# A change to a kernel

A Trainium2 kernel in raw Bass. Each change is traced through the code before it is run; then its result is given, and at the end why.

## The inputs

From the reference program:

~~~python
kernel_name = 'mk_flamingo_gated_d2_seqx_r8_f5a1db'
~~~

The reference program's inputs, by name, type and shape:

~~~text
x: float32 [2, 256, 512]
ctx_4096: float32 [2, 512, 512]
mask_SxS2_bk0: bool [256, 512]
g_xattn: float32 [2]
g_ffn: float32 [2]
L0_xattn_x1_scale: float32 [1]
L0_xattn_x1_zp: float32 [1]
L0_xattn_x2_scale: float32 [1]
L0_xattn_x2_zp: float32 [1]
L0_ffn_W_base: float32 [512, 512]
L0_ffn_b_base: float32 [512]
L0_ffn_enc0: float32 [32, 512]
L0_ffn_enc1: float32 [8, 512]
L0_ffn_coefs0: float32 [3, 512, 32]
L0_ffn_coefs1: float32 [3, 512, 8]
L0_ffn_mask0: bool [3, 512, 32]
L0_ffn_mask1: bool [3, 512, 8]
L1_xattn_w_q: float32 [512, 512]
L1_xattn_w_k: float32 [128, 512]
L1_xattn_w_v: float32 [128, 512]
L1_xattn_w_out: float32 [512, 512]
L1_ffn_w_gate: float32 [1376, 512]
L1_ffn_w_up: float32 [1376, 512]
L1_ffn_w_down: float32 [512, 1376]
~~~

## The kernel

This version passes the check below. Parts that the changes do not touch are left out, as marked.

~~~python
from contextlib import ExitStack
import numpy as np
import concourse.bass as bass
from concourse import mybir
P = 128
B, SQ, SK, D = 2, 256, 512, 512
NT = B * SQ // P
KT = D // P
# ... lines 9 to 25 stand in the diff
HIDE = -(2.0 ** 127)
EPS = 1e-5
# ... lines 28 to 39 stand in the diff
    ("load_adapters",), ("ln0", 0, 1), ("load_x", 1), ("load_x", 2), ("ln0", 0, 2), ("vones",), ("ln0", 0, 3),
    ("ln0", 0, 4), ("cquant", 0), ("csum", 0), ("ln0", 0, 5), ("xstats", 1), ("ln0q", 0), ("load_dft", 0),
    ("load_enc",), ("q1T", 0), ("warm", 0, 4, 10), ("xstats", 2), ("load_dft", 1), ("xstats", 3), ("load_wT", 1),
    ("load_wT", 3), ("load_bias",), ("load_wT", 2), ("adapters",), ("ln0", 1, 1), ("ln0", 1, 2), ("load_wkv",),
    ("ln0", 1, 3), ("ln0", 1, 4), ("ln0", 1, 5), ("ln0q", 1), ("r", 0), ("p", 0), ("vt",), ("pick",),
    ("load_ctxT", 0), ("ln0r", 1), ("we",), ("load_mask",), ("ln1", 0, 0), ("load_ctxT", 3), ("k", 1, 0),
# ... lines 46 to 52 stand in the diff
    ("ln1", 1, 1), ("hT", 0, 2), ("cquant", 1), ("ln1", 1, 2), ("ln1", 1, 3), ("k", 1, 3), ("ln1", 1, 4),
# ... lines 54 to 60 stand in the diff
FILL = {
    1: [("v", 1, 3), ("hT", 1, 2)], 4: [("q", 1, 0)], 6: [("vcopy", 1)],
    7: [("q", 1, 1), ("fternary", 0, 1), ("ksplit", 1), ("fternary", 0, 2), ("q", 1, 2)],
# ... lines 64 to 116 left out
S_BANKS, T_BANKS = 3, 2
KEEP_FROM = 8
# ... lines 119 to 124 stand in the diff
    s = list(PREPARATION)
    steps = 4 * NCHUNK
# ... lines 127 to 148 left out
    kind = use[0]
    other = {"k": "ksplit", "q": "qsplit", "v": "vcopy", "y0": "y0up", "y1": "y1up", "y2": "y2up", "o": "oev"}
    if kind in other:
        return (other[kind],) + use[1:]
    return {"we": ("we",), "g": ("gu",) + use[1:] + (0,), "u": ("hidden",) + use[1:]}.get(kind, use)
def psum_uses(stages):
    at = {stage: n for n, stage in enumerate(stages)}
    where, count, busy_until = {}, [0] * 8, [-1] * 8
# ... lines 157 to 169 left out
    for now, stage in enumerate(stages):
        kind = stage[0]
# ... lines 172 to 189 left out
        elif kind in ("k", "v", "q", "y0", "y1", "y2"):
            if stage[2] == 0:
                take(stage[:2], now, pool)
        elif kind in ("warm", "vt", "csum", "q1T", "r", "p", "hT", "oT", "aT", "f1T", "f2T", "fscale", "qpick", "keepT"):
            take(stage, now, pool)
    return where
def gated_blocks_kernel(nc, x_in, ctx_in, ctxT_in, mask_in, scalars_in, wT_in, bias_in, enc_in, coef_in,
                        cmask_in, dft_in, wqT_in, wkvT_in, woT_in, wg_in, wu_in, wd_in, out):
    SCHEDULE = schedule()
    USE = psum_uses(SCHEDULE)
    ctx = ExitStack()
    with ctx:
        def sb(name, shape, dt):
            return ctx.enter_context(nc.sbuf_tensor(name, shape, dt))
        def sem(name):
            return ctx.enter_context(nc.semaphore(name))
# ... lines 206 to 208 left out
        x = sb("x", [P, NT, D], F32)
        q2 = sb("q2", [P, B, KT, D], BF16)
# ... lines 211 to 222 stand in the diff
        tern = [sb(f"ternary{i}", [P, n], BF16) for i, n in enumerate((KT * FF, KT * FF, FT * D))]
        we_sb = tern[2][:, 0:2 * KT * D].bitcast(F32).rearrange("p (k n) -> p k n", k=KT)
        stage_w = sb("stage_w", [P, FT * D], F32)
        big = sb("big", [P, 4 * ST * 512], F32)
        ctx_n = big[:, 0:B * KT * D].rearrange("p (b k n) -> p b k n", b=B, k=KT)
        ctx_T = big[:, B * KT * D:2 * B * KT * D].rearrange("p (b k n) -> p b k n", b=B, k=KT)
        pt = big[:, :].rearrange("p (g s n) -> p g s n", g=4, s=ST)
# ... lines 230 to 236 stand in the diff
        o_sb = mixed[:, 0:512]
        attn = mixed[:, 512:1024]
# ... lines 239 to 242 left out
        h0 = aT[:, :, :].rearrange("p k n -> p (k n)")
        hq = sb("hq", [P, D], BF16)
        hqT = sb("hqT", [P, KT, P], BF16)
        q1, q1T = hq, hqT
        hqTs = (hqT, hT[:, 0:KT // 2, :].rearrange("p a n -> p (a n)").bitcast(BF16).rearrange("p (k n) -> p k n", k=KT))
        product = sb("product", [P, D], F32)
        hid_qTs = (sb("hid_qT", [P, FT, P], BF16)[:, :, :],
# ... lines 250 to 260 stand in the diff
        coef_rows = coef.rearrange("p k e r -> p k (e r)")
        cmask = early[:, 3 * D:3 * D + KT * NE * RR // 4].bitcast(U8).rearrange("p (k e r) -> p k e r", k=KT, e=NE)
        mask_u8 = early[:, 3 * D + P:3 * D + P + SQ // P * SK // 4].bitcast(U8).rearrange("p (a s) -> p a s", s=SK)
# ... lines 264 to 272 left out
        mx_top = mx[:, :, :, :].rearrange("p c k h -> p (c k h)").bitcast(BF16).rearrange(
            "p (c k h two) -> p c k h two", c=3, k=3, two=2)[:, :, :, :, 1]
        rec = sb("rec", [P, HG, 4], F32)
        fs = sb("fs", [P, 2, 12], F32)
        wsum = sb("wsum", [P, 3, 4], F32)
# ... lines 278 to 285 stand in the diff
        ld_enc = sem("enc_loaded")
# ... lines 287 to 289 left out
        ld_ctx0 = [sem(f"ctx0_loaded{k}") for k in range(KT)]
# ... lines 291 to 301 stand in the diff
        kones_ready = sem("kones_ready")
        pick_step = sem("pick_step")
        pick_ready = sem("pick_ready")
# ... lines 305 to 320 left out
        adapters_ready = sem("adapters_ready")
# ... lines 322 to 331 stand in the diff
        hq_ready = sem("hq_ready")
# ... lines 333 to 341 left out
        pool_step = sem("pool_step")
# ... lines 343 to 349 left out
        def fill(use):
            return filled[USE[use][0]]
        def drain(use):
            return drained[USE[use][0]]
        def wait_filled(eng, use):
            i, before = USE[use]
            eng.wait_ge(filled[i], before + 1)
            return bank[i]
        def wait_drained(eng, use):
            i, before = USE[use]
            eng.wait_ge(drained[i], before + 1)
        def tb(t):
            return t // (SQ // P), t % (SQ // P)
# ... lines 363 to 367 left out
        HT_READER = {s: (("y0", s[1]) if s[2] == 1 else ("q", s[1])) for s in HT_ORDER}
        LN_H = [s for s in SCHEDULE if s[0] in ("ln1", "ln2") and s[2] == LN_PARTS - 1]
        KEEPS = [s for s in SCHEDULE if s[0] == "keep"]
        SPLITS = [s for s in SCHEDULE if s[0] in ("ksplit", "qsplit")]
# ... lines 372 to 377 stand in the diff
                    sp.dma_start(x[:, i, :], x_in[:, i, :]).then_inc(ld_x[i], 16)
                elif kind == "load_ctx":
                    if i < KT:
                        sp.dma_start(ctx_n[:, 0, i], ctx_in[0, :, i]).then_inc(ld_ctx0[i], 16)
                    else:
                        sp.dma_start(ctx_n[:, 1], ctx_in[1]).then_inc(ld_ctx1, 16)
                elif kind == "load_ctxT":
                    sp.dma_start(ctx_T[:, i // KT, i % KT], ctxT_in[i // KT, :, i % KT]).then_inc(ld_ctxT[i], 16)
                elif kind == "load_wkv":
                    sp.dma_start(wkvT, wkvT_in).then_inc(ld_wkv, 16)
# ... lines 388 to 392 left out
                elif kind == "load_enc":
                    sp.wait_ge(enc_cleared, 1)
                    for half in range(2):
                        sp.dma_start(enc[64 * half:64 * half + RR, :], enc_in).then_inc(ld_enc, 16)
                elif kind == "load_wT":
                    sp.dma_start(wT[:, i, :], wT_in[:, i]).then_inc(ld_wT[i], 16)
                elif kind == "load_bias":
                    sp.dma_start(bias[:, :], bias_in.partition_broadcast(P)).then_inc(ld_bias, 16)
                elif kind == "load_wq":
                    sp.dma_start(wqT[:, :, :], wqT_in).then_inc(ld_wq, 16)
                elif kind == "load_mask":
                    sp.dma_start(mask_u8, mask_in).then_inc(ld_mask, 16)
# ... lines 405 to 443 stand in the diff
                    sp.dma_start(out[t * P:(t + 1) * P, :], x[:, t, :]).then_inc(out_stored, 16)
# ... lines 445 to 450 stand in the diff
            nc.gpsimd.memset(minus, -1.0).then_inc(minus_ready, 1)
            nc.gpsimd.memset(unround[:, 0:1], -16.0 * ROUND).then_inc(unround_ready, 1)
            nc.gpsimd.memset(unround[:, 1:2], -(ROUND + 128)).then_inc(unround_ready, 1)
            nc.gpsimd.memset(ident_f[:, :], 0.0).then_inc(pool_step, 1)
            pool.wait_ge(pool_step, 1)
# ... lines 456 to 491 stand in the diff
                    if KEEPS.index(stage) == 0:
                        wait_drained(pool, ("keepT",))
                    wait_drained(pool, ("t", c, i))
                    p = pt[:, c % 4, i, :].bitcast(I32).rearrange("p (h q) -> p h q", h=HG)
                    nt = c // NG % (SQ // P)
                    nc.gpsimd.tensor_tensor(p, p, keep[:, nt, KEEP_ST.index(i):KEEP_ST.index(i) + 1, :].broadcast_to([P, HG, P]),
                                            ALU.mult).then_inc(kept, 1)
# ... lines 499 to 543 left out
        def _(pe):
            mm, tr = nc.tensor.matmul, nc.tensor.transpose
            for stage in SCHEDULE:
                kind, t = stage[0], (stage[1] if len(stage) > 1 else 0)
                b, nt = tb(t)
# ... lines 549 to 564 left out
                elif kind == "we":
                    pe.wait_ge(ld_enc, 32)
                    wait_drained(pe, ("vt",))
                    for k in range(KT):
                        o = free_bank(pe, ("we", k))
                        mm(o[:, :], enc[:, k * P:(k + 1) * P], vt_sb[:, :], start=True,
                           stop=True).then_inc(fill(("we", k)), 1)
                elif kind == "csum":
                    pe.wait_ge(ctx_quantised, KT * (t + 1))
                    o = free_bank(pe, stage)
                    for k in range(KT):
                        i = mm(o[:, :], ones_b[:, :], q2[:, t, k, :], start=(k == 0), stop=(k == KT - 1))
                    i.then_inc(fill(stage), 1)
                elif kind == "q1T":
                    pe.wait_ge(consts_ready, 1)
# ... lines 580 to 586 stand in the diff
                    o = free_bank(pe, stage)
                    for k in range(KT):
                        i = mm(o[:, 0:1], q1T[:, k, :], ones_b[:, 0:1], start=(k == 0), stop=(k == KT - 1))
                    i.then_inc(fill(stage), 1)
                elif kind == "p":
# ... lines 592 to 596 left out
                    i.then_inc(fill(stage), 1)
# ... lines 598 to 603 left out
                elif kind == "y0":
# ... lines 605 to 611 left out
                    if k == KT - 1:
                        i.then_inc(fill(("y0", t)), 1)
                elif kind == "q":
# ... lines 615 to 619 left out
                    for k in range(KT):
                        i = mm(o[:, c * P:(c + 1) * P], wqT[:, k, c * P:(c + 1) * P], hT[:, k, :],
                               start=(k == 0), stop=(k == KT - 1))
# ... lines 623 to 641 stand in the diff
                    if k == 0:
                        pe.wait_ge(ld_wkv, 16)
                    pe.wait_ge(ld_ctxT[KT * t + k], 16)
                    i = mm(o[:, :], wkvT[:, 0, k, :], ctx_T[:, t, k, :], start=(k == 0), stop=(k == KT - 1))
                    if k == KT - 1:
                        i.then_inc(fill(("k", t)), 1)
                elif kind == "v":
# ... lines 649 to 657 left out
                    if c == ST - 1:
                        i.then_inc(fill(("v", t)), 1)
                elif kind == "fscale":
                    pe.wait_ge(dve_wsum, t + 1)
                    o = free_bank(pe, stage)
# ... lines 663 to 702 stand in the diff
                    pe.wait_ge(consts_ready, 1)
                    o = free_bank(pe, stage)[:, 0:256].bitcast(BF16)
# ... lines 705 to 711 stand in the diff
                    b = tb(sc // 2)[0]
# ... lines 713 to 715 left out
                    o = bank[USE[("o", sc)][0]]
                    if by_keep(4 * sc + 3, s):
                        pe.wait_ge(kept, KEEPS.index(("keep", 4 * sc + 3, s)) + 1)
# ... lines 719 to 725 stand in the diff
                    sc = stage[1]
                    wait_drained(pe, ("o", sc))
# ... lines 728 to 730 left out
                    i.then_inc(fill(stage), 1)
                elif kind == "aT":
                    half = stage[2]
                    wait_drained(pe, ("oT", 2 * t + half))
# ... lines 735 to 737 left out
                    i.then_inc(fill(stage), 1)
                elif kind == "y1":
                    k = stage[2]
# ... lines 741 to 747 stand in the diff
                elif kind == "f1T":
# ... lines 749 to 755 stand in the diff
                    w = stage[3]
                    use = ("gu"[w],) + stage[1:3]
# ... lines 758 to 763 left out
                    i.then_inc(fill(use), 1)
                elif kind == "f2T":
                    k0, k1 = blocks(t)[stage[2]]
# ... lines 767 to 773 stand in the diff
                    if stage[2] == 0:
                        pe.wait_ge(ternary_ready, 12)
                    k0, k1 = ((0, 4), (4, 8), (8, FT))[stage[2]]
# ... lines 777 to 781 left out
                    if stage[2] == 2:
                        i.then_inc(fill(("y2", t)), 1)
        @block.scalar
        def _(act):
            fn = nc.scalar.activation
# ... lines 787 to 789 left out
            for stage in SCHEDULE:
# ... lines 791 to 839 left out
                elif kind == "q1T":
# ... lines 841 to 843 left out
                    fn(q1T[:, :, :], o.rearrange("p (k n) -> p k n", k=KT), ACT.Copy).then_inc(drain(stage), 1)
                elif kind == "hT":
# ... lines 846 to 849 left out
                    fn(hT[:, :, :], o[:, :].rearrange("p (k n) -> p k n", k=KT), ACT.Copy).then_inc(drain(stage), 1)
# ... lines 851 to 872 stand in the diff
                    act.wait_ge(vones_ready, 1)
                    ov = o[:, :].rearrange("p (s g d) -> p s g d", s=ST, g=NG)
                    fn(vp[:, t * ST:(t + 1) * ST, :, 0:DH], ov, ACT.Copy).then_inc(drain(("v", t)), 1)
# ... lines 876 to 881 stand in the diff
                       accum_out=wsum[:, w, i:i + 1]).then_inc(abs_done, 1)
                elif kind == "fternary" and stage[2] not in CLAMPED:
# ... lines 884 to 887 left out
                    fn(tern[w][:, piece(w, i)], stage_w[:, piece(w, i)], ACT.Tanh, scale=16.0,
                       bias=unround[:, 0:1]).then_inc(ternary_ready, 1)
# ... lines 890 to 897 stand in the diff
                    sc = c // 4
                    if sc and c % 4 == 0:
                        if s < ST - 1:
                            act.wait_ge(pv_done, 3 * (sc - 1) + s + 1)
                        else:
                            wait_filled(act, ("o", sc - 1))
# ... lines 904 to 909 left out
                elif kind == "oev":
                    sc = stage[1]
# ... lines 912 to 922 left out
                elif kind == "f1T":
                    o = wait_filled(act, stage)[:, 0:256].bitcast(BF16)
                    wait_filled(act, (("p", NT - 1), ("q", NT - 1))[t] if t < 2 else ("u", t - 2, 2))
                    fn(hqTs[t % 2][:, :, :], o.rearrange("p (k n) -> p k n", k=KT), ACT.Copy).then_inc(drain(stage), 1)
                elif kind == "gu" and stage[3] == 0:
                    c0, n = FCH[stage[2]]
# ... lines 929 to 932 left out
                    if t > 1 and stage[2] == 0:
# ... lines 934 to 941 stand in the diff
                elif kind == "f2T":
                    k0, k1 = blocks(t)[stage[2]]
                    o = wait_filled(act, stage)[:, 0:(k1 - k0) * P // 2].bitcast(BF16)
                    if t > 1:
                        wait_filled(act, ("y2", t - 2))
                    fn(hid_qTs[t % 2][:, k0:k1, :], o.rearrange("p (k n) -> p k n", n=P), ACT.Copy).then_inc(drain(stage), 1)
        @block.vector
        def _(dve):
            v = nc.vector
            steps, last = [0], {}
# ... lines 952 to 957 left out
            def norm_part(which, src, dst, k, cols=slice(0, 1), done=None):
                stats, moments, newton = norm[which]
                half, y, u, w = (newton[:, i, cols] for i in range(4))
# ... lines 961 to 997 left out
            for stage in SCHEDULE:
                kind, t = stage[0], (stage[1] if len(stage) > 1 else 0)
                b, nt = tb(t)
# ... lines 1001 to 1073 left out
                elif kind == "bias" and t == 0:
                    dve.wait_ge(ld_bias, 16)
                    v.tensor_scalar(bias[:, :], bias[:, :], th[:, 2:3], None, ALU.mult).then_inc(bias_scaled, 1)
                elif kind == "y0up":
                    o = wait_filled(dve, ("y0", t))
                    dve.wait_ge(bias_added, t + 1)
                    v.scalar_tensor_tensor(out=x[:, t, :], in0=o[:, :], scalar=th[:, 2:3], in1=x[:, t, :],
                                           op0=ALU.mult, op1=ALU.add).then_inc(drain(("y0", t)), 1)
# ... lines 1082 to 1092 stand in the diff
                    dve.wait_ge(alive_ready, 1)
                    for i in range(SQ // P):
                        v.tensor_scalar(maskb[:, i, :], mask_u8[:, i, :], alive[:, i:i + 1], -HIDE, ALU.subtract,
                                        ALU.mult).then_inc(mask_ready, 1)
                    dve.wait_ge(mask_ready, SQ // P)
                elif kind == "keepT":
                    o = wait_filled(dve, stage)[:, 0:256].bitcast(BF16)
                    dve.wait_ge(first_added, 2 * (NT - 1))
                    v.tensor_scalar(keep.rearrange("p a s q -> p (a s q)"), o, -1.0, 1.0, ALU.max, ALU.add).then_inc(drain(stage), 1)
                elif kind == "s":
                    j = stage[1]
                    c, hh = j // 4, j % 4
                    o = wait_filled(dve, stage)
# ... lines 1106 to 1112 stand in the diff
                                           mx[:, c % 3, 0, hh:hh + 1]).then_inc(drain(stage), 1)
                elif kind == "oT":
                    sc = stage[1]
                    ov = wait_filled(dve, stage)[:, :].rearrange("p (h g s) -> p h g s", h=HG, g=4)
                    if sc >= 2:
                        wait_filled(dve, ("aT", sc // 2 - 1, sc % 2))
# ... lines 1119 to 1121 left out
                    v.tensor_tensor(dst, ov[:, :, :, 0:DH], rec[:, :, :].unsqueeze(3).broadcast_to([P, HG, 4, DH]),
                                    ALU.mult).then_inc(drain(stage), 1)
# ... lines 1124 to 1164 left out
                elif kind == "hidden":
                    c0, n = FCH[stage[2]]
# ... lines 1167 to 1282 left out
~~~

## The check

Each version is built for the chip and then run in the instruction-level simulator with its race detector on. The run must end, and the outputs must be finite and agree with the reference within bounds. A version can fail by a data race, a semaphore race, a deadlock, NaN or inf, wrong values, a read of memory that it has not written, or a refusal by the build. The simulator fills memory that was never written with NaN and refuses most reads of bytes that still belong to an earlier tile.

## Change 1, to the kernel above

~~~diff
--- before.py
+++ after.py
@@ -9,17 +9,20 @@
 NH, DH, NG = 32, 16, 8
 HG = NH // NG
 ST = SK // P
-NTERM = 6
-Q_TERMS = ((0, 1, 2), (3, 4), (5,))
-NPICK = 2
-KS = NTERM * DH
-KM = KS + 3
+HALF = P // 2
+NM = 3
+M_ROW = 2 * DH
+KM = 3 * DH + NM
+Q_ROWS = ((0, DH), (M_ROW + NM,))
+K_ROWS = ((0, M_ROW + NM), (DH,))
+GROUPS = (0, 4, 1, 5, 2, 6, 3, 7)
 FF = 1376
 FT = -(-FF // P)
 FCH = ((0, 512), (512, 512), (1024, FF - 1024))
 NE, R0, R1 = 3, 32, 8
 RR = R0 + R1
 VW = 32
+VS = 24
 NCHUNK = NT * NG
 NSC = NCHUNK // 4
 ROUND = 12582912.0
@@ -28,12 +31,13 @@
 RSQRT_SEED = 520464379.0
 ROOT_G = -0.5 / (2.0 / 3.0) ** 0.4
 F32, BF16, I32, U8, U32 = (mybir.dt.float32, mybir.dt.bfloat16, mybir.dt.int32, mybir.dt.uint8, mybir.dt.uint32)
+F32R = mybir.dt.float32r
 ALU = mybir.AluOpType
 ACT = mybir.ActivationFunctionType
 AX = mybir.AxisListType
 LN_PARTS = 6
-LAG_T = 11
-LAG_PV = 25
+LAG_T = 12
+LAG_PV = 26
 PREPARATION = [
     ("load_ctx", 3), ("warm", 0, 0, 42), ("load_ctx", 0), ("load_x", 0), ("scalars",), ("load_ctxT", 1),
     ("warm", 0, 1, 60), ("products",), ("load_ctx", 1), ("xstats", 0), ("load_x", 3), ("load_ctx", 2),
@@ -46,7 +50,7 @@
     ("ln1", 0, 1), ("k", 1, 1), ("ln1", 0, 2), ("ln1", 0, 3), ("ln0", 2, 5), ("k", 0, 0), ("load_wT", 0),
     ("load_ctxT", 6), ("load_ones",), ("q1T", 1), ("ln1", 0, 4), ("load_ctxT", 4), ("ln1", 0, 5), ("hT", 0, 1),
     ("k", 0, 1), ("bias", 0), ("r", 1), ("load_ctxT", 5), ("load_gate",), ("y0", 0, 0), ("load_ctxT", 7),
-    ("ln0q", 2), ("y0", 0, 1), ("y0", 0, 2), ("ln0r", 2), ("mask",), ("k", 1, 2), ("load_ctx", 4), ("fabs", 0, 0),
+    ("ln0q", 2), ("y0", 0, 1), ("y0", 0, 2), ("ln0r", 2), ("mask",), ("load_maskx",), ("k", 1, 2), ("load_ctx", 4), ("fabs", 0, 0),
     ("y0", 0, 3), ("load_ctxT", 2), ("fabs", 0, 1), ("p", 1), ("y0up", 0), ("ln2", 0, 0), ("k", 0, 2),
     ("fabs", 0, 2), ("ln2", 0, 1), ("load_wq",), ("ln2", 0, 2), ("v", 0, 0), ("fabs", 0, 3), ("ln2", 0, 3),
     ("ln2", 0, 4), ("k", 0, 3), ("v", 0, 1), ("ln2", 0, 5), ("ksplit", 0), ("ln1", 1, 0), ("fsum", 0), ("v", 0, 2),
@@ -54,7 +58,7 @@
     ("v", 1, 0), ("ln1", 1, 5), ("v", 0, 3), ("q", 0, 0), ("fscale", 0), ("qsplit", 0), ("q", 0, 1), ("q", 0, 2),
     ("q", 0, 3), ("ln0", 3, 5), ("v", 1, 1), ("bias", 1), ("hT", 1, 1), ("q1T", 2), ("fround", 0, 0), ("csum", 1),
     ("y0", 1, 0), ("y0", 1, 1), ("y0", 1, 2), ("y0", 1, 3), ("ln0q", 3), ("v", 1, 2), ("ln0r", 3), ("y0up", 1),
-    ("vcopy", 0), ("qpick", 0, 0), ("r", 2), ("qpick", 0, 1), ("fround", 0, 1), ("fclamp", 0, 0), ("fclamp", 0, 1),
+    ("vcopy", 0), ("qpick", 0), ("r", 2), ("fround", 0, 1), ("fclamp", 0, 0), ("fclamp", 0, 1),
     ("fround", 0, 2), ("fternary", 0, 0), ("p", 2), ("ln2", 1, 0), ("ln2", 1, 1), ("ln2", 1, 2), ("ln2", 1, 3),
     ("q1T", 3), ("ln2", 1, 4), ("fclamp", 0, 2), ("fround", 0, 3), ("ln2", 1, 5), ("fclamp", 0, 3),
 ]
@@ -119,6 +123,8 @@
 KEEP_ST = (0, 2)
 def by_keep(c, s):
     return c >= KEEP_FROM and s in KEEP_ST
+def place(g):
+    return g // (NG // 2) * HALF, g % (NG // 2)
 def blocks(t):
     return ((0, 4), (4, 8), (8, FT)) if t == NT - 1 else ((0, 8), (8, FT))
 def schedule():
@@ -211,12 +217,16 @@
         wT = sb("wT", [P, KT, D], F32)
         wqT = sb("wqT", [P, KT, D], F32)
         woT = sb("woT", [P, KT, D], F32)
-        vp = sb("vp", [P, B * ST, NG, VW], F32)
-        kst = sb("kst", [P, B, NG, SK], BF16)
-        qst = sb("qst", [P, 2, NH, P], BF16)
+        vflat = sb("vp", [P, B * ST * NG * VS + VW - VS], F32)
+        vp = vflat[:, 0:B * ST * NG * VS].rearrange("p (s g d) -> p s g d", g=NG, d=VS)
+        kst = sb("kst", [P, B, NG // 2, SK], F32R)
+        qst = sb("qst", [P, 2, NH // 2, P], F32R)
         maskb = sb("maskb", [P, SQ // P, SK], BF16)
+        maskx = sb("maskx", [P, SQ // P, SK], BF16)
         ident_f = sb("ident_f", [P, P], F32)
-        ident_b = sb("ident_b", [P, HG, P], BF16)
+        ident_b = sb("ident_b", [P, P], BF16)
+        ident_h = sb("ident_h", [P, HG, HALF], BF16)
+        pick = sb("pick", [P, 2, KM + HALF], F32R)
         ones_f = sb("ones_f", [P, P], F32)
         ones_b = sb("ones_b", [P, P], BF16)
         bias = sb("bias", [P, D], F32)
@@ -230,7 +240,6 @@
         hid = sb("hid", [P, KT * D + 64], F32)
         dft = hid[:, 0:KT * D].rearrange("p (k n) -> p k n", k=KT)
         gates = (hid[:, 0:FF], stage_w[:, 0:FF])
-        pick = hid[0:32, 0:2 * 3 * KS // 2].bitcast(BF16).rearrange("p (e a t d) -> p e a t d", e=2, a=3, t=NTERM)
         hid_qs = (hid[:, FF:FF + FT * P // 2].bitcast(BF16), stage_w[:, FF:FF + FT * P // 2].bitcast(BF16))
         mixed = sb("mixed", [P, 2 * KT * P], F32)
         wkvT = mixed[:, :].rearrange("p (w k n) -> p w k n", w=2, k=KT)
@@ -250,11 +259,11 @@
                    stage_w[:, FF + FT * P // 2:FF + FT * P].bitcast(BF16).rearrange("p (k n) -> p k n", k=FT))
         keep = product[:, :].bitcast(I32).rearrange("p (a s q) -> p a s q", a=SQ // P, s=len(KEEP_ST))
         alive = sb("alive", [P, SQ // P], F32)
-        qs = sb("qs", [P, D], F32)
-        parts = sb("parts", [P, 3, D], BF16)
+        parts = sb("parts", [P, 2, D], F32R)
         junk = sb("junk", [P, 2, SK], BF16)
-        minus = junk[0:KM - KS, 0:1, :]
-        early = qst[:, 1, :, :].rearrange("p a b -> p (a b)").bitcast(F32)
+        minus = junk[0:NM, :, :].rearrange("p a s -> p (a s)").bitcast(F32).rearrange("p (a s) -> p a s", a=1)
+        zeros = stage_w[0:NM, 0:SK].rearrange("p (a s) -> p a s", a=1)
+        early = tern[1][:, 0:4 * D * 2].bitcast(F32)
         enc = early[:, 0:D]
         vt_sb = early[:, D:2 * D]
         coef = early[:, 2 * D:2 * D + KT * NE * RR].rearrange("p (k e r) -> p k e r", k=KT, e=NE)
@@ -278,8 +287,9 @@
         wmean = sb("wmean", [P, 3], F32)
         wscale = sb("wscale", [P, 3], F32)
         wtot = sb("wtot", [P, 3], F32)
-        q_dram = [nc.dram_tensor(f"q_parts{t}", (3, DH, NH * P), BF16, kind="Internal").ap() for t in range(NT)]
-        k_dram = [nc.dram_tensor(f"k_parts{b}", (3, DH, NG * SK), BF16, kind="Internal").ap() for b in range(B)]
+        q_dram = [nc.dram_tensor(f"q_parts{t}", (2, DH, NH * P), F32, kind="Internal").ap() for t in range(NT)]
+        k_dram = [nc.dram_tensor(f"k_parts{b}", (2, DH, NG * SK), F32, kind="Internal").ap() for b in range(B)]
+        z_dram = nc.dram_tensor("zero_rows", (NM, NH * P // 2), F32, kind="Internal").ap()
         ld_x = [sem(f"x_loaded{t}") for t in range(NT)]
         ld_scal, ld_coef, ld_wq, ld_wkv, ld_wo, ld_mask, ld_bias = (
             sem(n + "_loaded") for n in ("scalars", "coefs", "wq", "wkv", "wo", "mask", "bias"))
@@ -291,11 +301,15 @@
         ld_ctx1 = sem("ctx1_loaded")
         ld_ctxT = [sem(f"ctxT_loaded{i}") for i in range(B * KT)]
         ld_ffn = [sem(f"ffn_loaded{w}") for w in range(3)]
-        parts_stored = [sem(f"parts_stored{i}") for i in range(3)]
+        parts_stored = [sem(f"parts_stored{i}") for i in range(2)]
+        zeros_ready = sem("zeros_ready")
+        zeros_stored = sem("zeros_stored")
+        maskx_loaded = sem("maskx_loaded")
         k_stacked = [sem(f"k_stacked{b}") for b in range(B)]
         q_stacked = [sem(f"q_stacked{t}") for t in range(NT)]
         out_stored = sem("out_stored")
         consts_ready = sem("consts_ready")
+        halves_ready = sem("halves_ready")
         ones_ready = sem("ones_ready")
         vones_ready = sem("vones_ready")
         minus_ready = sem("minus_ready")
@@ -322,10 +336,7 @@
         alive_ready = sem("alive_ready")
         mask_ready = sem("mask_ready")
         kept = sem("kept")
-        float_copied = sem("float_copied")
-        remainder_ready = sem("remainder_ready")
-        part2_ready = sem("part2_ready")
-        part3_ready = sem("part3_ready")
+        upper_ready = sem("upper_ready")
         max_halved = sem("max_halved")
         max_split = sem("max_split")
         pv_done = sem("pv_done")
@@ -372,6 +383,8 @@
         block = ctx.enter_context(nc.Block())
         @block.sync
         def _(sp):
+            sp.wait_ge(zeros_ready, 1)
+            sp.dma_start(z_dram.rearrange("p (a s) -> p a s", s=SK), zeros.broadcast_to([NM, NG // 2, SK])).then_inc(zeros_stored, 16)
             for stage in SCHEDULE:
                 kind, i = stage[0], (stage[1] if len(stage) > 1 else 0)
                 if kind == "load_x":
@@ -405,39 +418,50 @@
                 elif kind == "load_ones":
                     sp.wait_ge(minus_ready, 1)
                     for b in range(B):
-                        sp.dma_start(kst[KS:KM, b, :, :], minus.broadcast_to([KM - KS, NG, SK])).then_inc(kones_ready, 16)
+                        for r in (M_ROW, HALF + M_ROW):
+                            sp.dma_start(kst[r:r + NM, b, :, :].bitcast(F32), minus.broadcast_to([NM, NG // 2, SK])).then_inc(kones_ready, 16)
+                elif kind == "load_maskx":
+                    sp.wait_ge(mask_ready, SQ // P)
+                    sp.dma_start(maskx[0:HALF, :, :], maskb[HALF:P, :, :]).then_inc(maskx_loaded, 16)
+                    sp.dma_start(maskx[HALF:P, :, :], maskb[0:HALF, :, :]).then_inc(maskx_loaded, 16)
                 elif kind == "load_gate":
+                    sp.wait_ge(zeros_stored, 16)
                     sp.dma_start(stage_w[:, 0:WFF[0][1]], WFF[0][0]).then_inc(ld_ffn[0], 16)
                 elif kind == "load_wo":
-                    sp.dma_start(woT[:, :, :], woT_in).then_inc(ld_wo, 16)
+                    for c, g in enumerate(GROUPS):
+                        sp.dma_start(woT[c % 2 * HALF:(c % 2 + 1) * HALF, c // 2, :],
+                                     woT_in[g % 2 * HALF:(g % 2 + 1) * HALF, g // 2, :]).then_inc(ld_wo, 16)
                 elif kind in ("ksplit", "qsplit"):
                     n, i = SPLITS.index(stage), stage[1]
                     dram, done = (k_dram[i], k_stacked[i]) if kind == "ksplit" else (q_dram[i], q_stacked[i])
-                    for part in range(3):
+                    for part in range(2):
                         if part == 0:
+                            sp.wait_ge(upper_ready, n + 1)
+                        else:
                             wait_drained(sp, (kind[0], i))
-                        else:
-                            sp.wait_ge((part2_ready, part3_ready)[part - 1], n + 1)
                         sp.dma_start(dram[part].rearrange("d (g n) -> g d n", g=NG),
-                                     parts[:, part, :]).then_inc(parts_stored[part], 16)
+                                     parts[:, part, :].bitcast(F32)).then_inc(parts_stored[part], 16)
                     if kind == "qsplit" and i >= 2:
                         wait_filled(sp, ("t", NG * (i - 2) + NG - 1, ST - 1))
-                    if kind == "qsplit" and i == 1:
-                        wait_filled(sp, ("we", KT - 1))
-                        sp.wait_ge(mask_ready, SQ // P)
-                    if kind == "ksplit":
-                        for part in range(3):
-                            sp.wait_ge(parts_stored[part], 16 * (n + 1))
-                        for term, count in ((0, 3), (3, 2), (5, 1)):
-                            sp.dma_start(kst[term * DH:(term + count) * DH, i, :, :],
-                                         dram[0:count].rearrange("a d n -> (a d) n")).then_inc(done, 16)
-                    else:
-                        h0 = 0 if i else NPICK * HG
-                        for part, terms in enumerate(Q_TERMS):
-                            sp.wait_ge(parts_stored[part], 16 * (n + 1))
-                            for term in terms:
-                                sp.dma_start(qst[term * DH:(term + 1) * DH, i % 2, h0:NH, :],
-                                             dram[part, :, h0 * P:NH * P]).then_inc(done, 16)
+                    if kind == "qsplit":
+                        h0 = 0 if i else HG
+                        for r in (M_ROW, HALF + M_ROW):
+                            sp.wait_ge(zeros_stored, 16)
+                            sp.dma_start(qst[r:r + NM, i % 2, h0:NH // 2, :].bitcast(F32),
+                                         z_dram[:, h0 * P:NH * P // 2]).then_inc(done, 16)
+                    for part in range(2):
+                        sp.wait_ge(parts_stored[part], 16 * (n + 1))
+                        for half in range(2):
+                            c0 = half * NG // 2 * (SK if kind == "ksplit" else HG * P)
+                            if kind == "ksplit":
+                                for r in K_ROWS[part]:
+                                    r += half * HALF
+                                    sp.dma_start(kst[r:r + DH, i, :, :].bitcast(F32), dram[part, :, c0:c0 + NG // 2 * SK]).then_inc(done, 16)
+                            else:
+                                for r in Q_ROWS[part]:
+                                    r += half * HALF
+                                    sp.dma_start(qst[r:r + DH, i % 2, h0:NH // 2, :].bitcast(F32),
+                                                 dram[part, :, c0 + h0 * P:c0 + NH * P // 2]).then_inc(done, 16)
                 elif kind == "y2up":
                     t = stage[1]
                     wait_drained(sp, ("y2", t))
@@ -445,6 +469,7 @@
             sp.wait_ge(out_stored, 16 * NT)
         @block.gpsimd
         def _(pool):
+            nc.gpsimd.memset(zeros, 0.0).then_inc(zeros_ready, 1)
             nc.gpsimd.memset(ones_b[:, :], 1.0).then_inc(ones_ready, 1)
             nc.gpsimd.memset(ones_f[:, :], 1.0).then_inc(ones_ready, 1)
             nc.gpsimd.memset(enc, 0.0).then_inc(enc_cleared, 1)
@@ -456,36 +481,29 @@
             nc.gpsimd.affine_select(out=ident_f[:, :], in_=ident_f[:, :], compare_op=ALU.not_equal, fill=1.0, base=0,
                                     pattern=[[-1, P]], channel_multiplier=1).then_inc(pool_step, 1)
             pool.wait_ge(pool_step, 2)
-            nc.gpsimd.tensor_copy(ident_b[:, 0, :], ident_f[:, :]).then_inc(consts_ready, 1)
-            nc.gpsimd.tensor_copy(ident_b[:, 1, :], ident_f[:, :]).then_inc(consts_ready, 1)
-            pool.wait_ge(consts_ready, 2)
-            nc.gpsimd.tensor_copy(ident_b[:, 2:4, :].rearrange("p a b -> p (a b)").bitcast(U32),
-                                  ident_b[:, 0:2, :].rearrange("p a b -> p (a b)").bitcast(U32)).then_inc(pool_step, 1)
-            pool.wait_ge(pool_step, 3)
+            nc.gpsimd.tensor_copy(ident_b[:, :], ident_f[:, :]).then_inc(consts_ready, 1)
+            nc.gpsimd.tensor_tensor(ident_h[:, :, :], ident_f[:, 0:HALF].unsqueeze(1).broadcast_to([P, HG, HALF]),
+                                    ident_f[:, HALF:P].unsqueeze(1).broadcast_to([P, HG, HALF]), ALU.add).then_inc(halves_ready, 1)
             for stage in SCHEDULE:
                 kind = stage[0]
                 if kind == "pick":
-                    wait_filled(pool, ("vt",))
-                    for e in range(2):
-                        flat = pick[:, e, :, :, :].rearrange("p a t d -> p (a t) d")
-                        nc.gpsimd.memset(flat, 0.0).then_inc(pick_step, 1)
-                        pool.wait_ge(pick_step, 2 * e + 1)
-                        nc.gpsimd.affine_select(out=flat, in_=flat, compare_op=ALU.not_equal, fill=1.0, base=-DH * e,
-                                                pattern=[[0, 3 * NTERM], [-1, DH]], channel_multiplier=1).then_inc(pick_step, 1)
-                        pool.wait_ge(pick_step, 2 * e + 2)
-                    for part in range(3):
-                        for term in range(NTERM):
-                            if term not in Q_TERMS[part]:
-                                nc.gpsimd.memset(pick[:, :, part, term, :], 0.0).then_inc(pick_ready, 1)
-                    pool.wait_ge(pick_ready, 2 * NTERM)
+                    nc.gpsimd.memset(pick[:, :, :].bitcast(F32), 0.0).then_inc(pick_step, 1)
+                    pool.wait_ge(pick_step, 1)
+                    for half in range(2):
+                        for part in range(2):
+                            for row in Q_ROWS[part]:
+                                col = pick[:, part, half * HALF + row:half * HALF + row + DH]
+                                nc.gpsimd.affine_select(out=col, in_=col.bitcast(F32), compare_op=ALU.not_equal, fill=1.0,
+                                                        base=-HALF * half, pattern=[[-1, DH]],
+                                                        channel_multiplier=1).then_inc(pick_ready, 1)
                 elif kind == "we":
                     for k in range(KT):
                         pool.wait_ge(ld_wT[k], 16)
                         wait_drained(pool, ("we", k))
                         nc.gpsimd.tensor_tensor(wT[:, k, :], wT[:, k, :], we_sb[:, k, :], ALU.add).then_inc(base_added, 1)
                 elif kind == "vones":
-                    nc.gpsimd.memset(vp[:, :, :, :], 0.0).then_inc(pool_step, 1)
-                    pool.wait_ge(pool_step, 4)
+                    nc.gpsimd.memset(vflat[:, :], 0.0).then_inc(pool_step, 1)
+                    pool.wait_ge(pool_step, 3)
                     nc.gpsimd.memset(vp[:, :, :, DH:DH + 1], 1.0).then_inc(vones_ready, 1)
                 elif kind == "keep":
                     c, i = stage[1:]
@@ -580,7 +598,7 @@
                     pe.wait_ge(q1_ready, t + 1)
                     o = free_bank(pe, stage)[:, 0:256].bitcast(BF16)
                     for k in range(KT):
-                        i = tr(o[:, k * P:(k + 1) * P], q1[:, k * P:(k + 1) * P], ident_b[:, 0, :])
+                        i = tr(o[:, k * P:(k + 1) * P], q1[:, k * P:(k + 1) * P], ident_b[:, :])
                     i.then_inc(fill(stage), 1)
                 elif kind == "r":
                     wait_drained(pe, ("q1T", t))
@@ -623,19 +641,13 @@
                     if c == KT - 1:
                         i.then_inc(fill(("q", t)), 1)
                 elif kind == "qpick":
-                    g = stage[2]
                     n = SPLITS.index(("qsplit", 0))
                     o = free_bank(pe, stage)
-                    pe.wait_ge(pick_ready, 2 * NTERM)
-                    for part in range(3):
-                        if g == 0:
-                            if part == 0:
-                                wait_drained(pe, ("q", 0))
-                            else:
-                                pe.wait_ge((part2_ready, part3_ready)[part - 1], n + 1)
-                        i = mm(o[0:KS, :], pick[:, g, part, :, :], parts[0:32, part, :], start=(part == 0),
-                               stop=(part == 2))
-                    i.then_inc(fill(stage), 1)
+                    pe.wait_ge(pick_ready, 6)
+                    pe.wait_ge(upper_ready, n + 1)
+                    mm(o[0:HALF + KM, :], pick[:, 0, :], parts[:, 0, :], start=True, stop=False)
+                    wait_drained(pe, ("q", 0))
+                    mm(o[0:HALF + KM, :], pick[:, 1, :], parts[:, 1, :], start=False, stop=True).then_inc(fill(stage), 1)
                 elif kind == "k":
                     k = stage[2]
                     o = bank_at(pe, ("k", t), k)
@@ -663,40 +675,46 @@
                     mm(o[:, 0:1], ones_f[:, :], wtot[:, t:t + 1], start=True, stop=True).then_inc(fill(stage), 1)
                 elif kind == "s":
                     j = stage[1]
-                    tile, g, hh = j // 32, j // 4 % NG, j % 4
-                    if tile == 0 and g < NPICK:
-                        if hh == 0:
-                            wait_drained(pe, ("qpick", 0, g))
-                            pe.wait_ge(k_stacked[0], 16 * 3)
-                    elif (tile == 0 and j == NPICK * HG) or (tile and j % 32 == 0):
-                        pe.wait_ge(q_stacked[tile], 16 * NTERM)
+                    tile, hh = j // 32, j % 4
+                    r, g = place(GROUPS[j // 4 % NG])
+                    if j == 0:
+                        wait_drained(pe, ("qpick", 0))
+                        pe.wait_ge(kones_ready, 16 * 2 * B)
+                        pe.wait_ge(k_stacked[0], 16 * 6)
+                    elif j == 2 * HG or (tile and j % 32 == 0):
+                        pe.wait_ge(q_stacked[tile], 16 * 8)
                         if tile:
-                            pe.wait_ge(k_stacked[tb(tile)[0]], 16 * 3)
+                            pe.wait_ge(k_stacked[tb(tile)[0]], 16 * 6)
                     o = free_bank(pe, stage)
-                    mm(o[:, :], qst[0:KS, tile % 2, g * HG + hh, :], kst[0:KS, tb(tile)[0], g, :], start=True,
+                    mm(o[:, :], qst[r:r + KM, tile % 2, g * HG + hh, :], kst[r:r + KM, tb(tile)[0], g, :], start=True,
                        stop=True).then_inc(fill(stage), 1)
                 elif kind == "m":
                     c = stage[1]
+                    r = place(GROUPS[c % NG])[0] + M_ROW
                     pe.wait_ge(max_split, c + 1)
                     o = free_bank(pe, stage)
                     for hh in range(HG):
-                        i = mm(o[KS:KM, hh * P:(hh + 1) * P], mx_top[:, c % 3, :, hh], ident_b[:, 0, :], start=True, stop=True)
+                        i = mm(o[r:r + NM, hh * P:(hh + 1) * P], mx_top[:, c % 3, :, hh], ident_b[:, :], start=True, stop=True)
                     i.then_inc(fill(stage), 1)
                 elif kind == "t":
                     c, s = stage[1:]
-                    tile, g = c // NG, c % NG
+                    tile = c // NG
+                    r, g = place(GROUPS[c % NG])
                     b, nt = tb(tile)
                     if s == 0:
                         wait_drained(pe, ("m", c))
                         if c == 0:
-                            pe.wait_ge(kones_ready, 16 * B)
-                            pe.wait_ge(pool_step, 3)
-                            pe.wait_ge(mask_ready, SQ // P)
+                            pe.wait_ge(halves_ready, 1)
+                            pe.wait_ge(maskx_loaded, 32)
                     o = free_bank(pe, stage)
-                    i = mm(o[:, :], kst[0:KM, b, g, s * P:(s + 1) * P],
-                           qst[0:KM, tile % 2, g * HG:(g + 1) * HG, :], start=True, stop=by_keep(c, s))
+                    i = mm(o[:, :], kst[r:r + KM, b, g, s * P:(s + 1) * P],
+                           qst[r:r + KM, tile % 2, g * HG:(g + 1) * HG, :], start=True, stop=by_keep(c, s))
                     if not by_keep(c, s):
-                        i = mm(o[:, :], maskb[:, nt, s * P:(s + 1) * P], ident_b[:, :, :], start=False, stop=True)
+                        oh = o[:, :].rearrange("p (h n) -> p h n", h=HG)
+                        for half in range(2):
+                            same = maskb if half * HALF == r else maskx
+                            i = mm(oh[:, :, half * HALF:(half + 1) * HALF], same[r:r + HALF, nt, s * P:(s + 1) * P],
+                                   ident_h[r:r + HALF, :, :], start=False, stop=(half == 1))
                     i.then_inc(fill(stage), 1)
                 elif kind == "keepT":
                     pe.wait_ge(mask_ready, SQ // P)
@@ -705,7 +723,7 @@
                     for n in range(SQ // P):
                         for i, st in enumerate(KEEP_ST):
                             k = len(KEEP_ST) * n + i
-                            last = tr(o[:, k * P:(k + 1) * P], maskb[:, n, st * P:(st + 1) * P], ident_b[:, 0, :])
+                            last = tr(o[:, k * P:(k + 1) * P], maskb[:, n, st * P:(st + 1) * P], ident_b[:, :])
                     last.then_inc(fill(stage), 1)
                 elif kind == "pv":
                     sc, s = stage[1:]
@@ -719,7 +737,8 @@
                     else:
                         wait_drained(pe, ("t", 4 * sc + 3, s))
                     for gi in range(4):
-                        i = mm(o[gi * VW:(gi + 1) * VW, :], vp[:, b * ST + s, (sc % 2) * 4 + gi, :], pt[:, gi, s, :],
+                        v0 = ((b * ST + s) * NG + GROUPS[(sc % 2) * 4 + gi]) * VS
+                        i = mm(o[gi * VW:(gi + 1) * VW, :], vflat[:, v0:v0 + VW], pt[:, gi, s, :],
                                start=(s == 0), stop=(s == ST - 1))
                     i.then_inc(pv_done if s < ST - 1 else fill(("o", sc)), 1)
                 elif kind == "oT":
@@ -741,7 +760,7 @@
                     o = bank_at(pe, ("y1", t), k)
                     if k % 2 == 0:
                         wait_drained(pe, ("aT", t, k // 2))
-                        pe.wait_ge(ld_wo, 16)
+                        pe.wait_ge(ld_wo, 16 * NG)
                     i = mm(o[:, :], aT[:, k, :], woT[:, k, :], start=(k == 0), stop=(k == KT - 1))
                     if k == KT - 1:
                         i.then_inc(fill(("y1", t)), 1)
@@ -749,7 +768,7 @@
                     pe.wait_ge(hq_ready, t + 1)
                     o = free_bank(pe, stage)[:, 0:256].bitcast(BF16)
                     for k in range(KT):
-                        i = tr(o[:, k * P:(k + 1) * P], hq[:, k * P:(k + 1) * P], ident_b[:, 0, :])
+                        i = tr(o[:, k * P:(k + 1) * P], hq[:, k * P:(k + 1) * P], ident_b[:, :])
                     i.then_inc(fill(stage), 1)
                 elif kind == "gu":
                     c0, n = FCH[stage[2]]
@@ -767,7 +786,7 @@
                     pe.wait_ge(hid_q_ready, 2 * t + stage[2] + 1)
                     o = free_bank(pe, stage)[:, :].bitcast(BF16)
                     for k in range(k0, k1):
-                        i = tr(o[:, (k - k0) * P:(k - k0 + 1) * P], hid_qs[t % 2][:, k * P:(k + 1) * P], ident_b[:, 0, :])
+                        i = tr(o[:, (k - k0) * P:(k - k0 + 1) * P], hid_qs[t % 2][:, k * P:(k + 1) * P], ident_b[:, :])
                     i.then_inc(fill(stage), 1)
                 elif kind == "y2":
                     o = bank_at(pe, ("y2", t), stage[2])
@@ -851,22 +870,17 @@
                 elif kind in ("ksplit", "qsplit"):
                     n = SPLITS.index(stage)
                     use = ("k" if kind == "ksplit" else "q", t)
-                    scale = 1.0 if kind == "ksplit" else DH ** -0.5
                     o = wait_filled(act, use)
                     if n:
-                        act.wait_ge(part3_ready, n)
+                        wait_drained(act, (SPLITS[n - 1][0][0], SPLITS[n - 1][1]))
                         if SPLITS[n - 1] == ("qsplit", 0):
-                            wait_filled(act, ("qpick", 0, NPICK - 1))
-                        for part in range(3):
+                            wait_filled(act, ("qpick", 0))
+                        for part in range(2):
                             act.wait_ge(parts_stored[part], 16 * n)
-                    fn(qs[:, :], o[:, :], ACT.Copy, scale=scale).then_inc(float_copied, 1)
-                    fn(parts[:, 0, :], o[:, :], ACT.Copy, scale=scale).then_inc(drain(use), 1)
-                    act.wait_ge(remainder_ready, n + 1)
-                    fn(parts[:, 1, :], qs[:, :], ACT.Copy).then_inc(part2_ready, 1)
+                    fn(parts[:, 0, :], o[:, :], ACT.Copy, scale=1.0 if kind == "ksplit" else DH ** -0.5).then_inc(upper_ready, 1)
                 elif kind == "qpick":
                     o = wait_filled(act, stage)
-                    g = stage[2]
-                    fn(qst[0:KS, 0, g * HG:(g + 1) * HG, :], o[0:KS, :].rearrange("p (h n) -> p h n", h=HG),
+                    fn(qst[0:HALF + KM, 0, 0:HG, :], o[0:HALF + KM, :].rearrange("p (h n) -> p h n", h=HG),
                        ACT.Copy).then_inc(drain(stage), 1)
                 elif kind == "vcopy":
                     o = wait_filled(act, ("v", t))
@@ -876,6 +890,9 @@
                 elif kind == "fabs":
                     w, i = stage[1:]
                     act.wait_ge(ld_ffn[w], 16)
+                    if w == 1 and i == 0:
+                        wait_filled(act, ("we", KT - 1))
+                        act.wait_ge(mask_ready, SQ // P)
                     if w == 2:
                         act.wait_ge(base_added, KT)
                     fn(tern[w][:, piece(w, i)], stage_w[:, piece(w, i)], ACT.Abs,
@@ -890,8 +907,10 @@
                 elif kind == "m":
                     c = stage[1]
                     o = wait_filled(act, stage)
-                    fn(qst[KS:KM, c // NG % 2, c % NG * HG:(c % NG + 1) * HG, :],
-                       o[KS:KM, :].rearrange("p (h n) -> p h n", h=HG), ACT.Copy).then_inc(drain(stage), 1)
+                    r, g = place(GROUPS[c % NG])
+                    r += M_ROW
+                    fn(qst[r:r + NM, c // NG % 2, g * HG:(g + 1) * HG, :],
+                       o[r:r + NM, :].rearrange("p (h n) -> p h n", h=HG), ACT.Copy).then_inc(drain(stage), 1)
                 elif kind == "t":
                     c, s = stage[1:]
                     o = wait_filled(act, stage)
@@ -934,8 +953,6 @@
                         act.wait_ge(hid_q_ready, 2 * (t - 1))
                     if t == 0 and stage[2] == 0:
                         wait_filled(act, ("vt",))
-                        for g in range(NPICK):
-                            wait_filled(act, ("qpick", 0, g))
                     fn(gate[:, c0:c0 + n], o[:, 0:n], ACT.Relu).then_inc(drain(("g",) + stage[1:3]), 1)
                     wait_drained(act, ("g",) + stage[1:3])
                     fn(gate[:, c0:c0 + n], gate[:, c0:c0 + n], ACT.Square).then_inc(gate_squared, 1)
@@ -1082,11 +1099,11 @@
                     wait_drained(dve, ("y0", t))
                 elif kind in ("ksplit", "qsplit"):
                     n = SPLITS.index(stage)
-                    dve.wait_ge(float_copied, n + 1)
-                    wait_drained(dve, (kind[0], t))
-                    v.tensor_tensor(qs[:, :], qs[:, :], parts[:, 0, :], ALU.subtract).then_inc(remainder_ready, 1)
-                    dve.wait_ge(part2_ready, n + 1)
-                    v.tensor_tensor(parts[:, 2, :], qs[:, :], parts[:, 1, :], ALU.subtract).then_inc(part3_ready, 1)
+                    o = wait_filled(dve, (kind[0], t))
+                    dve.wait_ge(upper_ready, n + 1)
+                    v.scalar_tensor_tensor(out=parts[:, 1, :], in0=o[:, :], scalar=1.0 if kind == "ksplit" else DH ** -0.5,
+                                           in1=parts[:, 0, :].bitcast(F32), op0=ALU.mult,
+                                           op1=ALU.subtract).then_inc(drain((kind[0], t)), 1)
                 elif kind == "mask":
                     dve.wait_ge(ld_mask, 16)
                     v.tensor_reduce(alive[:, :], mask_u8[:, :, :], AX.X, ALU.max).then_inc(alive_ready, 1)
@@ -1106,7 +1123,7 @@
                     if j >= 2:
                         wait_drained(dve, ("s", j - 2))
                     elif j == 0:
-                        dve.wait_ge(kones_ready, 16 * B)
+                        dve.wait_ge(kones_ready, 16 * 2 * B)
                     if hh == 0 and c >= 3:
                         wait_filled(dve, ("m", c - 3))
                     v.tensor_tensor_reduce(junk[:, j % 2, :], o[:, :], maskb[:, tb(c // NG)[1], :], 1.0, HIDE, ALU.add, ALU.max,
~~~

### Trace

1. Hunks in order.
   - Constants: HALF=64, NM=3, M_ROW=32, KM=51, new row tables, GROUPS, VS=24, larger lags.
   - Schedule: `load_maskx` added, one `qpick`.
   - Buffers: `vflat`, F32R `kst`/`qst`/`pick`/`parts`, `maskx`, `ident_h`; `early` moves to tern[1]; `zeros` sits in stage_w.
   - DRAM and semaphores: F32 parts, `z_dram`, `zeros_*`, `maskx_loaded`, `halves_ready`, `upper_ready`.
   - SP: zero store, ones rows, maskx, permuted woT, new split DMAs.
   - Pool: zeros, ident_h, pick, vones count.
   - PE: qpick, s, m, t, pv, y1. ACT: splits, qpick, fabs, m. DVE: second part, kones count.

2. Space per partition. kst 2·4·512·4=16384, unchanged; qst 2·16·128·4=16384, unchanged. vflat 1544·4=6176 against 8192. maskx +2048, ident_b −768, ident_h +512, pick +920, parts +1024, qs −2048. The net is −328 bytes.

3. Row layout. q part 0 goes to rows 0 and 16, part 1 to row 35; k part 0 goes to rows 0 and 35, part 1 to row 16. The products are hi·hi, hi·lo, lo·hi, with rows 32–34 for the max. The rows 0–50 are all covered, and 51–63 are never read, since s and t slice `r:r+KM`. Copies of the rounded parts use `.bitcast(F32)` on the SBUF side, so no DMA casts on the SP queue.

4. Do the stacked counts agree? k: part 0 gives 2 halves × 2 rows=4, part 1 gives 2, so 6, waited at `16 * 6`. q: two zero-row DMAs plus 4 plus 2 = 8, waited at `16 * 8`. Ones rows: 2 batches × 2 rows = 4 DMAs = 64 = `16 * 2 * B`. woT: 8 DMAs = `16 * NG`. maskx: 2 DMAs = 32. All equal.

5. The s matmul now reads the max rows. Are they zero? Tile 0, heads 0–3: qpick writes all 115 rows; `pick` has zero columns at 32–34 and 96–98, so zeros arrive. Other heads get z_dram through q_stacked. For tile 2 the buffer is reused only after `wait_filled(sp, ("t", 7, 3))`, so the zero DMA follows the last t of tile 0. m(c) is written after the maxima of all four s of chunk c, so it never lands before they are read. kst rows -1 are waited at j==0.

6. qpick. Affine value p−j−64·half selects partition 16·0+d for half 0 and 64+d for half 1, groups 0 and 4; these are GROUPS[0] and GROUPS[1] at `place` (0,0) and (64,0). The DMA for tile 0 starts at h0=4, and j==8 waits for it. pick_ready gets 2·(2+1)=6. The first matmul waits `upper_ready`, the second the drain of q 0. ACT overwrites parts only after qpick is filled and both stores are done; DVE's write follows the next upper_ready. Ordered.

7. DVE and ACT on one PSUM bank: ACT reads `o` then increments upper_ready; DVE waits n+1 before reading, and its increment is the drain. No bank conflict. DVE takes one PSUM input and one SBUF input, which is within what the Trainium skill's page "PSUM — Partial Sum Buffer" permits.

8. z_dram and stage_w. Pool's first instruction fills zeros; SP waits zeros_ready, stores [3,4,512] into [3,2048]. load_gate waits zeros_stored before overwriting. Readers wait zeros_stored too.

9. `early` in tern[1]. It needs 2048 floats = 4096 bf16 of 5504. Its writes by Pool and DMAs precede `fabs` w=1, which waits we filled (enc and vt_sb read; PE is past vt and coef) and mask_ready (mask_u8 read). The removed SP waits served the old alias in qst[:,1], which is gone.

10. SP stall at load_maskx. It waits mask_ready 2. DVE's mask needs ld_mask, issued earlier, and preceding ln stages on x 0–3. PE stages before it need ctxT 0, 1, 4, 5 and wT, all issued before. load_ctx 4, load_ctxT 2 and load_wq come after and serve later stages. No cycle appears.

11. Mask matmuls. r=0: half 0 uses maskb[0:64], half 1 uses maskx[0:64]=maskb[64:128]. r=64: half 0 uses maskx[64:128]=maskb[0:64], half 1 uses maskb. ident_h row q has its one at q%64. The output [128,4,64] falls inside the bank opened by the F32R matmul, in the same row half, so no second row tile enters that bank. Only the first has start=True.

12. pv reads 32 columns from slots of 24. Does it cross into bytes being written? Within a batch the extra 8 are the next group's v. At s=3 and group 7 of batch 0, v0=(3·8+7)·24=744, reading to 775, while batch 1 begins at 768. ACT's `vcopy 1` writes those columns. Group 7 occurs only for odd sc. The sc=1, s=3 matmul waits `wait_drained(pe, ("t", 7, 3))`, and that ACT instruction comes at or after step 31. vcopy 1 sits at FILL[6], that is step 6 or at most step 24 if the key is a chunk, hence earlier on ACT, whose queue the Trainium skill's page "PSUM — Partial Sum Buffer" calls strict FIFO. For sc=0 the groups are 0,4,1,5, which never reach batch 1. The wait covers the neighbour bytes.

13. Last slot: batch 1, s=3, group 7: v0=1512, to 1543, within 1544; the whole of vflat is cleared. pool_step is now 1, 2 and vones 3, matching. Output rows 24–31 hold finite values; oT uses 0:DH and the ones column at 16.

14. Group order. pt index c%4 pairs with GROUPS[(sc%2)*4+gi]; attn blocks come in chunk order, and woT block c takes group GROUPS[c] at 64-row granularity. oT's dst is left out; the aT half per sc fits a group-major layout.

15. m output starts at partition 32 or 96, both legal column tiles; ACT copies the same three rows. `minus` is 512 floats over both junk halves; DVE's first junk write waits 64. Dropping the qpick waits before the gate write is matched by pick leaving hid.

16. Legality of F32R with 115 stationary columns, and of affine_select writing F32R: the Trainium skill does not say. Both operands of every such matmul share the dtype, and compute outputs are typed F32R, so no printed line speaks against them.

17. Weighing: the riskiest access is pv's eight-column overread into batch 1, closed by the drain of t(7,3) behind vcopy 1 on ACT. The remaining doubt is a builder rule on F32R. The expected course is a pass.

Verdict before the run: it passes the check (chance of passing: 75 in 100).

### Result

The version passed the check. It also gave the right result on a Trainium2 chip.

## Why change 1 passed

A near version failed with a data race:

~~~text
RaceCondition: Serialization hazard (Pool instruction with Q7 core 4 reading SBUF partitions 64-79 then Pool instruction with Q7 core 0 reading SBUF partitions 64-79): the earlier instruction is Pool instruction #15 and engine Pool is only synchronized with Pool instructions through #14 when the current instruction issues; two Q7 cores both reading, or both writing, the same 16 SBUF partitions at the same time can corrupt data and hang the Pool engine (seen on trn2 hardware). Make the Pool engine wait for the earlier instruction's completion before it issues the current one.
Earlier instruction:
[cut]
~~~

From that version to this one:

~~~diff
--- before.py
+++ after.py
@@ -483,7 +483,6 @@
             pool.wait_ge(pool_step, 2)
             nc.gpsimd.tensor_copy(ident_b[:, :], ident_f[:, :]).then_inc(consts_ready, 1)
-            for half in range(2):
-                r = slice(half * HALF, (half + 1) * HALF)
-                nc.gpsimd.tensor_copy(ident_h[r, :, :], ident_f[r, r].unsqueeze(1).broadcast_to([HALF, HG, HALF])).then_inc(halves_ready, 1)
+            nc.gpsimd.tensor_tensor(ident_h[:, :, :], ident_f[:, 0:HALF].unsqueeze(1).broadcast_to([P, HG, HALF]),
+                                    ident_f[:, HALF:P].unsqueeze(1).broadcast_to([P, HG, HALF]), ALU.add).then_inc(halves_ready, 1)
             for stage in SCHEDULE:
                 kind = stage[0]
@@ -706,5 +705,5 @@
                         wait_drained(pe, ("m", c))
                         if c == 0:
-                            pe.wait_ge(halves_ready, 2)
+                            pe.wait_ge(halves_ready, 1)
                             pe.wait_ge(maskx_loaded, 32)
                     o = free_bank(pe, stage)
~~~

The easiest place to break is the Pool build of `ident_h`. In the passing version it is one `nc.gpsimd.tensor_tensor` over all 128 partitions. It starts at partition 0, as the `ident_b` copy just before it does, so each Q7 core reads the same 16 partitions in both. `ident_f[:, 0:HALF]` plus `ident_f[:, HALF:P]` gives row q its one at q % 64. `pool.wait_ge(pool_step, 2)` puts both behind the `affine_select`.

The near version copied each half with `ident_f[r, r]`. Its second copy starts at partition 64, so core 0 reads 64-79. The message pairs that with an earlier instruction whose core 4 reads 64-79. The partner is likely the `ident_b` copy, because no wait follows it and the first half copy stops at partition 63.

The rule is the message's: two Q7 cores must not read the same 16 partitions at once. The Trainium skill's page "GPSIMD Engine Reference" says consecutive Pool instructions are no barrier between cores, but it names only stale reads after writes. The other printed Pool operands start at partition 0 as well, the `pick` slices among them.

Elsewhere, `pv` reads eight columns past its slot. The whole of `vflat` is cleared, and `wait_drained(pe, ("t", 4 * sc + 3, s))` stands before the one read that crosses into batch 1 while that batch may be unwritten.

The trace in hindsight. The forecast was right. The counts of steps 4 and 6 and the mask placement of step 11 carry it, and they recount correctly. So do the -328 bytes of step 2 and columns 744 to 775 of step 12.

Step 16 is false in "compute outputs are typed F32R": `nc.gpsimd.memset(pick[:, :, :].bitcast(F32), 0.0)` writes a matmul operand as F32. The result settles this doubt, the 115 stationary columns and `affine_select` into F32R.

No step compared the start partitions of neighbouring Pool instructions, which is the risk the near run exposes. Step 11 checked only the contents of `ident_h`. Step 12 leaned on left-out schedule lines for the places of `vcopy` 1 and t(7,3), and step 14 on the left-out `dst`.

To carry over. When a change adds Pool compute instructions that read or write part of the partitions, count the Q7 cores from each operand's start partition and compare them with every earlier Pool instruction not yet waited for, even where both only read.
